# A change to a kernel

A Trainium2 kernel in Tile. Each change is traced through the code before it is run; then its result is given, and at the end why.

## The kernel

This version passes the check below. Parts that the changes do not touch are left out, as marked.

~~~python
from contextlib import ExitStack
import concourse.bass as bass
import concourse.tile as tile
from concourse import mybir
from concourse.masks import make_identity, make_upper_triangular
from concourse._compat import with_exitstack
F32 = mybir.dt.float32
I32 = mybir.dt.int32
U32 = mybir.dt.uint32
BF16 = mybir.dt.bfloat16
AF = mybir.ActivationFunctionType
ALU = mybir.AluOpType
AX = mybir.AxisListType
ET = mybir.EngineType
P = 128
HEAD_DIM = 16
LN_EPS = 1e-5
NORM_EPS = 1e-6
L2_EPS = 1e-12
GATE_EPS = 1e-9
CLAMPED = "the list is made on the chip and clamped to this range"
ORDERED = mybir.DependencyInfo(mybir.DependencyClass.NoSync, mybir.DependencyReason.SCHED_ONLY)
WRITTEN = mybir.DependencyInfo(mybir.DependencyClass.Sync, mybir.DependencyReason.DATA)
# ... lines 24 to 49 left out
):
    nc = tc.nc
    ctx.enter_context(tc.manual_schedule(engines={ET.PE, ET.SP, ET.DVE, ET.Activation}))
    B, S, D = x.shape
    E, _, F = w1.shape
    KD = D // P
    FC = F // P
    T = S // P
    NT = B * T
    H = P // HEAD_DIM
    VW = P + H
    NTOK = B * S
    CAP = NTOK
    NTILE = E * (CAP // P) + 1
    NSTEP = (2 * NTOK + E * (P - 1)) // P
    RA = B // 2
    NA = -(-(2 * RA * S - E * (P - 1)) // P)
    cpool = ctx.enter_context(tc.tile_pool(name="consts", bufs=1))
    dram = ctx.enter_context(tc.tile_pool(name="dram", bufs=1, space=bass.MemoryType.DRAM))
    w2pool = ctx.enter_context(tc.tile_pool(name="second", bufs=1))
    psum = ctx.enter_context(tc.tile_pool(name="psum", bufs=4, space=bass.MemoryType.PSUM))
    small = ctx.enter_context(tc.tile_pool(name="small", bufs=3))
    slots = dram.tile([NTILE, 2 * P], I32, name="slots")
    slot_rows = slots[:, :].rearrange("q (r c) -> (q r) c", c=2)
    rows_d = dram.tile([NTOK, D], F32, name="rows_d")
    out_rows = out.rearrange("b s d -> (b s) d")
    def ps(name):
        return psum.tile([P, 512], F32, tag="ps", name=name)
    def wide(name):
        return psum.tile([P, 512], F32, tag="wide", name=name)
    def const(name, shape, dtype=F32):
        return cpool.tile(shape, dtype, tag=name, name=name)
    def tokens(t, b):
        return t[S * b : S * (b + 1), :].rearrange("(s p) d -> p s d", p=P)
    x_rows = x.rearrange("b s d -> (b s) d")
    c_rows = cx.rearrange("b s d -> (b s) d")
    ident = const("ident", [P, P])
    make_identity(nc, ident)
    fpool = ctx.enter_context(tc.tile_pool(name="front", bufs=2))
    mpool = ctx.enter_context(tc.tile_pool(name="moe", bufs=2))
    def ft(tag, b, shape=None, bufs=2):
        return fpool.tile(shape or [P, T, D], F32, tag=tag, name=f"{tag}{b}", bufs=bufs)
    xs, cs = {}, {}
    def load(b):
        xs[b] = ft("x", b, bufs=4)
        cs[b] = ft("c", b, bufs=4)
        nc.sync.dma_start(xs[b], tokens(x_rows, b))
        (nc.sync if b else nc.scalar).dma_start(cs[b], tokens(c_rows, b))
    def weight_tile(name, n):
        return const(name, [P, KD, n])
    def fill(t, at, w, queue):
        queue.dma_start(t[:, :, at : at + w.shape[1]], w.rearrange("(k p) n -> p k n", p=P))
    load(0)
    zeros = const("zeros", [P, P])
    nc.vector.memset(zeros, 0.0)
    idle = ps("idle")
    for _ in range(8):
        nc.tensor.matmul(idle[:, 0:P], zeros, zeros, start=True, stop=True)
    mhalf = const("mhalf", [P, 2 * T])
    nc.gpsimd.memset(mhalf, -0.5)
    v_s = const("v", [P, T, KD, VW])
    nc.scalar.activation(
        v_s[:, :, :, P:VW], mhalf[:, 0:1, None, None].to_broadcast([P, T, KD, H]), AF.Exp,
        scale=0.0,
    )
    bq_c = const("bq_c", [P, KD])
    nc.gpsimd.dma_start(bq_c, bq.rearrange("(k p) -> p k", p=P))
    xwkv_s = weight_tile("xwkv_s", 2 * D)
    wq_s = weight_tile("wq_s", D)
    wkv_s = weight_tile("wkv_s", 2 * D)
    wo_s = weight_tile("wo_s", D)
    fill(xwkv_s, 0, xwk, nc.sync)
    fill(xwkv_s, D, xwv, nc.scalar)
    fill(wq_s, 0, wqT, nc.sync)
    fill(wkv_s, 0, wkT, nc.scalar)
    fill(wkv_s, D, wvT, nc.sync)
    bk_b = const("bk_b", [P, D])
    nc.gpsimd.dma_start(bk_b, bk.partition_broadcast(P))
    bv_b = const("bv_b", [P, D])
    nc.gpsimd.dma_start(bv_b, bv.partition_broadcast(P))
    load(1)
    n_b1 = E * FC
    n_rows = n_b1 + 2 * KD
    vrows = const("vrows", [n_rows, P])
    for i, v in enumerate((gamma, beta)):
        at = n_b1 + i * KD
        nc.gpsimd.dma_start(vrows[at : at + KD, :], v.rearrange("(k p) -> k p", p=P))
    nc.gpsimd.dma_start(vrows[0:n_b1, :], b1.rearrange("e (c p) -> (e c) p", p=P))
    bo_b = const("bo_b", [P, D])
    nc.gpsimd.dma_start(bo_b, bo.partition_broadcast(P))
    fill(wo_s, 0, woT, nc.sync)
    xwq_s = weight_tile("xwq_s", D)
    fill(xwq_s, 0, xwq, nc.sync)
    load(2)
    xwfc_s = weight_tile("xwfc_s", D)
    fill(xwfc_s, 0, xwfc, nc.sync)
    wg_s = weight_tile("wg_s", E)
    fill(wg_s, 0, wgT, nc.sync)
    headsx = const("headsx", [P, VW])
    triu = const("triu", [P, P])
# ... lines 150 to 157 left out
    before = const("before", [P, NT + 1, E], BF16)
    eye8 = const("eye8", [P, E])
    slot0 = const("slot0", [P, E])
    steps_f = const("steps_f", [1, NSTEP])
    upto = const("upto", [1, E, E])
    def iota_f(t, shape, pattern, base=0):
        ti = const(t.name + "_i", shape, I32)
        nc.gpsimd.iota(ti, pattern=pattern, base=base, channel_multiplier=0)
        nc.vector.tensor_copy(t, ti)
    def masks():
        blocks = [[-HEAD_DIM, H], [0, HEAD_DIM]]
        nc.gpsimd.memset(headsx[:, 0:P], 0.0)
        nc.gpsimd.affine_select(
            out=headsx[:, 0:P], in_=headsx[:, 0:P], compare_op=ALU.is_gt, fill=1.0,
            base=1 - HEAD_DIM, pattern=blocks, channel_multiplier=1,
        )
        nc.gpsimd.affine_select(
            out=headsx[:, 0:P], in_=headsx[:, 0:P], compare_op=ALU.is_ge, fill=0.0,
            base=0, pattern=blocks, channel_multiplier=1,
        )
        nc.vector.tensor_copy(
            headsx[:, P:VW], headsx[:, 0:P].rearrange("p (h c) -> p h c", c=HEAD_DIM)[:, :, 0]
        )
    def tables():
        make_upper_triangular(nc, triu, val=1.0, diag=False)
        nc.vector.tensor_copy(triu_h, triu)
        nc.gpsimd.memset(ones_h, 1.0)
        nc.gpsimd.memset(before[:, 0, :], 0.0)
        iota_f(eye8, [P, E], [[1, E]])
        nc.vector.tensor_scalar_mul(slot0, eye8, float(CAP))
        iota_f(steps_f, [1, NSTEP], [[1, NSTEP]])
        nc.vector.tensor_tensor(
            upto,
            eye8[0:1, :, None].to_broadcast([1, E, E]),
            eye8[0:1, None, :].to_broadcast([1, E, E]),
            ALU.is_ge,
        )
        nc.gpsimd.iota(
            pay[:, :, :, 0], pattern=[[P, NT], [0, 2]], base=0, channel_multiplier=1
        )
        nc.vector.tensor_copy(tok, pay[:, 0:T, 0, 0])
        iota_f(back, [P, P], [[-1, P]], P - 1)
        for t in range(T):
            nc.vector.tensor_tensor(
                tok_e[:, t],
                eye8[:, :, None].to_broadcast([P, E, E]),
                eye8[:, None, :].to_broadcast([P, E, E]),
                ALU.is_equal,
            )
            nc.vector.tensor_scalar_mul(tok_e[:, t], tok_e[:, t], tok[:, t : t + 1])
    def empty_slots():
        nc.gpsimd.memset(pads, 0)
        nc.gpsimd.memset(spare, 0)
        nc.gpsimd.iota(pads[:, :, 0], pattern=[[1, P]], base=0, channel_multiplier=0)
        nc.sync.dma_start(slots[0 : NTILE - 1, :], pads[:, :, :].rearrange("p r c -> p (r c)"))
        nc.sync.dma_start(
            slots[NTILE - 1 : NTILE, :], pads[0:1, :, :].rearrange("p r c -> p (r c)")
        )
# ... lines 216 to 220 left out
    def vector_columns():
        p = ps("pv")
        nc.tensor.transpose(p[:, 0:n_rows], vrows, ident[0:n_rows, 0:n_rows])
        nc.vector.tensor_copy(vcols, p[:, 0:n_rows])
    def query_bias():
        nc.vector.tensor_scalar_add(bq1, bq_c, 1.0)
        nc.vector.tensor_scalar_mul(bqn, bq_c, -1.0)
    gwg = const("gwg", [P, KD, E])
    glog = const("glog", [P, E])
    beta_w = const("beta_w", [P, KD, P])
    def gate_weights():
        for k in range(KD):
            nc.vector.tensor_scalar_mul(gwg[:, k, :], wg_s[:, k, :], gamma_c[:, k : k + 1])
            nc.vector.tensor_copy(
                beta_w[:, k, :], beta_c[:, k : k + 1].to_broadcast([P, P])
            )
    def gate_row():
        p = ps("pglog")
        for k in range(KD):
            nc.tensor.matmul(
                p[:, 0:E], beta_w[:, k, :], wg_s[:, k, :], start=(k == 0), stop=(k == KD - 1)
            )
        nc.vector.tensor_copy(glog, p[:, 0:E])
    behind = []
    def in_turn(ins):
        for name in behind:
            tc.add_manual_dep(ins.ins, name, ORDERED, reason="in the order of the source")
        behind[:] = [ins.ins.name]
    def stats(src, name):
        st = small.tile([P, T, 6], F32, tag="st", name=f"st_{name}")
        mv = small.tile([P, T, 2], F32, tag="mv", name=f"mv_{name}")
        for t in range(T):
            nc.vector.bn_stats(st[:, t, :], src[:, t, :])
            nc.vector.bn_aggr(mv[:, t, :], st[:, t, :])
        return mv
    def inverse_root(dst, src):
        n = src.shape[1]
        in_turn(nc.gpsimd.tensor_tensor(dst, src, mhalf[:, 0:n], ALU.pow))
    def norm_apply(dst, src, mv, rs):
        for t in range(T):
            nc.vector.tensor_scalar(
                dst[:, t, :], src[:, t, :], mv[:, t, 0:1], rs[:, t : t + 1],
                op0=ALU.subtract, op1=ALU.mult,
            )
    def norm_root(src, name):
        mv = stats(src, name)
        ve = small.tile([P, T], F32, tag="ve", name=f"ve_{name}")
        nc.vector.tensor_scalar_add(ve, mv[:, :, 1], LN_EPS)
        rs = small.tile([P, T], F32, tag="rs", name=f"rs_{name}")
        inverse_root(rs, ve)
        return mv, rs
    def inverse_length(ss, name):
        n = small.tile([P, T], F32, tag="l2n", name=f"l2n_{name}")
        in_turn(nc.gpsimd.tensor_scalar_max(n, ss, L2_EPS * L2_EPS))
        r = small.tile([P, T], F32, tag="l2r", name=f"l2r_{name}")
        inverse_root(r, n)
        return r
    def turned(src, name):
        p = ps(name)
        for k in range(KD):
            for t in range(T):
                at = k * S + t * P
                nc.tensor.transpose(p[:, at : at + P], src[:, t, k * P : (k + 1) * P], ident)
        return p.rearrange("p (k s) -> p k s", k=KD)
    def project(p, srcT, w, width, t):
        for k in range(KD):
            nc.tensor.matmul(
                p[:, 0:width], srcT[:, k, t * P : (t + 1) * P], w[:, k, 0:width],
                start=(k == 0), stop=(k == KD - 1),
            )
    def halves(p):
        return p.rearrange("p (t d) -> p t d", t=T)
    def first_stats(st):
        b = st["b"]
        st["n1"] = norm_root(xs[b], f"a{b}")
    def first_norm(st):
        b = st["b"]
        mv, rs = st["n1"]
        off = small.tile([P, T], F32, tag="off", name=f"off{b}")
        nc.vector.scalar_tensor_tensor(off, mv[:, :, 0], -1.0, rs, op0=ALU.mult, op1=ALU.mult)
        st["h"] = ft("h1", b, bufs=1)
        for t in range(T):
            nc.scalar.activation(
                st["h"][:, t, :], xs[b][:, t, :], AF.Identity,
                bias=off[:, t : t + 1], scale=rs[:, t : t + 1],
            )
    def residual(st):
        b = st["b"]
        in_turn(nc.gpsimd.tensor_tensor(
            xs[b], xs[b], bo_b[:, None, :].to_broadcast([P, T, D]), ALU.add
        ))
    def turn_context(st):
        b = st["b"]
        st["cT"] = ft("cT", b, [P, KD, S], bufs=1)
        nc.scalar.copy(st["cT"], turned(cs[b], f"ptc{b}"))
    def turn_normed(st):
        b = st["b"]
        st["hT"] = ft("hT", b, [P, KD, S], bufs=1)
        nc.scalar.copy(st["hT"], turned(st["h"], f"pth{b}"))
    def context(st, t):
# ... lines 321 to 323 left out
        if t == 0:
            st["ssk"] = small.tile([P, T], F32, tag="ssk", name=f"ssk{b}")
            st["vx"] = ft("tmp", f"vx{b}", bufs=2)
            st["prod"] = ft("prod", b, bufs=1)
        junk = fpool.tile([P, D], BF16, tag="junk", name=f"junkk{b}{t}", bufs=1)
# ... lines 329 to 333 left out
        if t + 1 == T:
            st["rn"] = inverse_length(st["ssk"], f"k{b}")
    def queries(st):
        b = st["b"]
        p = st["pq"] = ps(f"pq{b}").rearrange("p (m s) -> p m s", m=KD)
# ... lines 339 to 349 left out
        nc.scalar.activation(ex, ex, AF.Exp, scale=-1.0)
    def lift_queries(st):
        st["qT"] = ft("qT", st["b"], [P, KD, S])
        for m in range(KD):
            nc.vector.scalar_tensor_tensor(
                st["qT"][:, m, :], st["pq"][:, m, :], bq1[:, m : m + 1], st["exq"][:, m, :],
                op0=ALU.add, op1=ALU.max,
            )
    def keys(st, t):
        b = st["b"]
        p = wide(f"pkv{b}_{t}")
# ... lines 361 to 369 left out
        )
    def key_powers(st):
        ex = st["exk"] = ft("tmp", f"exk{st['b']}", bufs=2)
        nc.scalar.activation(ex, st["k"], AF.Relu, scale=-1.0)
        nc.scalar.activation(ex, ex, AF.Exp, scale=-1.0)
    def lift_keys(st):
        nc.vector.scalar_tensor_tensor(
            st["k"], st["k"], 1.0, st["exk"], op0=ALU.add, op1=ALU.max
        )
    def state(st):
        b = st["b"]
        whole = st["pstate"] = ps(f"pstate{b}")
# ... lines 382 to 392 left out
    def context_sum(st):
        b = st["b"]
        p = st["pstate"][:, KD * VW : KD * VW + KD]
        for m in range(KD):
            for t in range(T):
                nc.tensor.matmul(
                    p[:, m : m + 1], st["prod"][:, t, m * P : (m + 1) * P], st["rn"][:, t : t + 1],
                    start=(t == 0), stop=(t == T - 1),
                )
        st["kv"] = small.tile([P, KD], F32, tag="kvc", name=f"kvc{b}")
        nc.vector.tensor_copy(st["kv"], p)
    def attend(st):
        b = st["b"]
        st["o"] = ft("o", b, bufs=1)
        st["pat"] = []
        for t in range(T):
            p = ps(f"pat{b}_{t}")[:, 0 : KD * VW].rearrange("p (m c) -> p m c", m=KD)
            st["pat"].append(p)
            for m in range(KD):
                nc.tensor.matmul(
                    p[:, m, :], st["qT"][:, m, t * P : (t + 1) * P], st["kvz"][:, m, :],
                    start=True, stop=True,
                )
    def attended(st):
        b = st["b"]
        for t, p in enumerate(st["pat"]):
            den = small.tile([P, KD, H], F32, tag="den", name=f"den{b}_{t}")
            nc.vector.tensor_scalar_add(den, p[:, :, P:VW], NORM_EPS)
            nc.vector.reciprocal(den, den)
            nc.vector.tensor_tensor(
                st["o"][:, t, :].rearrange("p (m h c) -> p m h c", m=KD, h=H),
                p[:, :, 0:P].rearrange("p m (h c) -> p m h c", h=H),
                den[:, :, :, None].to_broadcast([P, KD, H, HEAD_DIM]),
                ALU.mult,
            )
    def turn_attended(st):
        b = st["b"]
        st["oT"] = ft("turned", f"oT{b}", [P, KD, S])
        nc.scalar.copy(st["oT"], turned(st["o"], f"pto{b}"))
    def attention_out(st):
        b = st["b"]
        p = st["po"] = halves(ps(f"po{b}"))
        for t in range(T):
            project(p[:, t, :], st["oT"], wo_s, D, t)
    def second_stats(st):
        b = st["b"]
        st["x1"] = ft("x1", b, bufs=1)
        nc.vector.tensor_tensor(st["x1"], st["po"], xs[b], ALU.add)
        st["n2"] = norm_root(st["x1"], f"b{b}")
    def second_norm(st):
        b = st["b"]
        st["h2"] = ft("h2", b, bufs=1)
        norm_apply(st["h2"], st["x1"], *st["n2"])
    def add_context(st, drain=False):
        b = st["b"]
        st["xc"] = ft("xc", b)
        if drain:
            nc.vector.tensor_tensor(st["xc"], st["x1"], cs[b], ALU.add)
        else:
            in_turn(nc.gpsimd.tensor_tensor(st["xc"], st["x1"], cs[b], ALU.add))
    def turn_second(st):
        b = st["b"]
        st["x2T"] = ft("turned", f"x2T{b}", [P, KD, S])
        nc.scalar.copy(st["x2T"], turned(st["h2"], f"pt2{b}"))
    def cross_queries(st):
        b = st["b"]
        p = halves(ps(f"pq2{b}"))
        for t in range(T):
            project(p[:, t, :], st["x2T"], xwq_s, D, t)
        st["q2"] = ft("q2", b, bufs=1)
        nc.scalar.copy(st["q2"], p)
        ss = small.tile([P, T], F32, tag="ssq", name=f"ssq{b}")
        junk = fpool.tile([P, D], BF16, tag="junk", name=f"junkq{b}", bufs=1)
        for t in range(T):
            nc.scalar.activation(junk, p[:, t, :], AF.Square, accum_out=ss[:, t : t + 1])
        st["rq"] = inverse_length(ss, f"q{b}")
    def turn_queries(st):
        b = st["b"]
        p = turned(st["q2"], f"ptq{b}")
        st["q2T"] = ft("turned", f"q2T{b}", [P, KD, S])
        for m in range(KD):
            nc.scalar.activation(
                st["q2T"][:, m, :], p[:, m, :], AF.Copy, scale=st["kv"][:, m : m + 1]
            )
    def cross_out(st):
        b = st["b"]
        p = halves(ps(f"pfc{b}"))
        for t in range(T):
            project(p[:, t, :], st["q2T"], xwfc_s, D, t)
        x2 = st["x2"] = ft("x2", b)
        for t in range(T):
            nc.vector.scalar_tensor_tensor(
                x2[:, t, :], p[:, t, :], st["rq"][:, t : t + 1], st["xc"][:, t, :],
                op0=ALU.mult, op1=ALU.add,
            )
        mv = stats(x2, f"c{b}")
        ve = small.tile([P, 2, T], F32, tag="ve2", name=f"ve2_{b}")
        nc.vector.tensor_scalar(
            ve[:, 0, :], mv[:, :, 1], 1.0 + LN_EPS, LN_EPS * LN_EPS, op0=ALU.mult, op1=ALU.add
        )
        nc.vector.tensor_scalar_add(ve[:, 1, :], mv[:, :, 1], LN_EPS)
        rs = small.tile([P, 2, T], F32, tag="rs2", name=f"rs2_{b}")
        inverse_root(rs.rearrange("p a t -> p (a t)"), ve.rearrange("p a t -> p (a t)"))
        st["n4"] = mv, rs
    def last_norms(st):
        b = st["b"]
        mv, rs = st["n4"]
        st["h4"] = ft("h4", b, bufs=1)
        norm_apply(st["h4"], st["x2"], mv, rs[:, 0, :])
        nc.sync.dma_start(tokens(rows_d, b), st["h4"])
        sb = st["sb"] = small.tile([P, 2, T], F32, tag="sb", name=f"sb{b}")
        nc.vector.tensor_scalar_add(sb[:, 0, :], rs[:, 1, :], 1.0)
        nc.vector.scalar_tensor_tensor(
            sb[:, 1, :], mv[:, :, 0], -1.0, rs[:, 1, :], op0=ALU.mult, op1=ALU.mult
        )
    def base(st):
        b = st["b"]
        x3 = st["x2"]
        for t in range(T):
            nc.scalar.activation(
                x3[:, t, :], x3[:, t, :], AF.Identity,
                bias=st["sb"][:, 1, t : t + 1], scale=st["sb"][:, 0, t : t + 1],
            )
        bases.append(nc.sync.dma_start(tokens(out_rows, b), x3).ins.name)
    def turn_last(st):
        b = st["b"]
        st["h4T"] = ft("turned", f"h4T{b}", [P, KD, S])
        nc.scalar.copy(st["h4T"], turned(st["h4"], f"pt4{b}"))
    puts, bases, sums = [], [], []
    def named(st):
        def new(name, shape, dtype=F32):
            t = st[name] = small.tile(shape, dtype, tag=name, name=f"{name}{st['b']}")
            return t
        return new
    def logits(st):
        b = st["b"]
        p = st["plog"] = ps(f"plog{b}")[:, 0 : T * E].rearrange("p (t e) -> p t e", e=E)
        for t in range(T):
            project(p[:, t, :], st["h4T"], gwg, E, t)
    def choose(st):
        new = named(st)
        at = st["b"] * T
        lg = new("lg", [P, T, E])
        nc.vector.tensor_tensor(
# ... lines 537 to 556 left out
        for t in range(T):
            nc.vector.tensor_tensor(
                before[:, at + t + 1, :], before[:, at + t, :], both[:, t, :], ALU.add
            )
    def powers(st, beside_gelu):
        ex = st["ex"]
        if not beside_gelu:
            nc.scalar.activation(ex, ex, AF.Exp)
            return
        th = named(st)("th", [P, T, E])
        nc.scalar.activation(th, ex, AF.Tanh, scale=0.5)
        nc.vector.tensor_scalar(ex, th, -1.0, 1.0, op0=ALU.mult, op1=ALU.add)
        nc.vector.reciprocal(ex, ex)
        nc.vector.scalar_tensor_tensor(ex, th, 1.0, ex, op0=ALU.add, op1=ALU.mult)
    def gates(st):
        new = named(st)
        at = st["b"] * T
        ex = st["ex"]
        sums = new("sums", [P, 2, T])
        nc.vector.tensor_reduce(sums[:, 0, :], ex, axis=AX.X, op=ALU.add)
        nc.vector.tensor_reduce(sums[:, 1, :], ex[:, :, 0:2], axis=AX.X, op=ALU.add)
        nc.vector.scalar_tensor_tensor(
# ... lines 579 to 587 left out
    def rank(st):
        b = st["b"]
        at = b * T
        p = st["prank"] = ps(f"prank{b}")[:, 0 : T * E]
        nc.tensor.matmul(
            p, ones_h, before[:, at : at + T, :].rearrange("p t e -> p (t e)"),
            start=True, stop=False,
        )
        nc.tensor.matmul(
            p, triu_h, st["both"].rearrange("p t e -> p (t e)"), start=False, stop=True
        )
    def without(st):
        free = small.tile([P, T, E], BF16, tag="free", name="free")
# ... lines 601 to 609 left out
        st["at"] = mpool.tile([P, T, E, P], BF16, tag="w1", name="at", bufs=3)
        st["free"] = free
    def spread(st, t):
        nc.vector.tensor_tensor(
            st["at"][:, t],
            back[:, None, :].to_broadcast([P, E, P]),
            st["free"][:, t, :, None].to_broadcast([P, E, P]),
            ALU.is_equal,
        )
    def fill_spare(st):
        p = ps("pspare")
        for t in range(T):
            for e in range(E):
                nc.tensor.matmul(
                    p[0:E, 0:P], tok_e[:, t, e, :], st["at"][:, t, e, :],
                    start=(t == 0 and e == 0), stop=(t == T - 1 and e == E - 1),
                )
        nc.vector.tensor_copy(spare[:, :, 0], p[0:E, 0:P])
        nc.sync.dma_start(
            slots[0 : NTILE - 1, :].rearrange("(e q) c -> e q c", e=E)[:, 0, :],
            spare.rearrange("e r c -> e (r c)"),
        )
    def place(st):
        new = named(st)
        at = st["b"] * T
        hot = st["hot"]
        slot = new("slot", [P, T, E])
# ... lines 637 to 642 left out
        nc.vector.tensor_tensor(
            hot, hot, slot[:, :, None, :].to_broadcast([P, T, 2, E]), ALU.mult
        )
        pos = new("pos", [P, T, 2])
# ... lines 647 to 649 left out
    def put(st, *ts):
        at, posi = st["b"] * T, st["posi"]
        earlier = list(behind)
        behind.clear()
        for t in ts or range(T):
            for c in range(2):
                ins = nc.gpsimd.indirect_dma_start(
                    out=slot_rows,
                    out_offset=bass.IndirectOffsetOnAxis(ap=posi[:, t, c : c + 1], axis=0),
                    in_=pay[:, at + t, c, :], in_offset=None,
                ).ins
                tc.declare_no_dep(
                    ins, group="slots", reason="every token and choice has a slot of its own"
                )
                tc.add_to_no_dep_group("slots", ins)
                for name in earlier:
                    tc.add_manual_dep(ins, name, ORDERED, reason="in the order of the source")
                puts.append(ins.name)
                behind.append(ins.name)
    w2_s = w2pool.tile([P, E, FC, D], F32, tag="w2", name="w2_s")
    w2_flat = w2_s.rearrange("p e c d -> p (e c d)")
    w1_rows = w1.rearrange("e d f -> (e d) f")
    b2_flat = b2.rearrange("e d -> (e d)")
    def load_second(e):
        nc.sync.dma_start(w2_s[:, e], w2[e].rearrange("(c p) d -> p c d", p=P))
    def plan_steps(name, after_row, n, tiles_of):
        def new(what, shape, dtype=F32):
            return const(f"{what}_{name}", shape, dtype)
        pc = ps(f"pcount_{name}")
        nc.tensor.matmul(
            pc[:, 0:E], ones_h, before[:, (after_row + 1) * T, :], start=True, stop=True
        )
        tiles, first = tiles_of(pc[0:1, 0:E], new)
        ends = new("ends", [1, E])
        running(ends, tiles, new("cum", [1, E, E]))
        past = new("past", [1, n, E])
        nc.vector.tensor_tensor(
            past,
            steps_f[:, 0:n, None].to_broadcast([1, n, E]),
            ends[:, None, :].to_broadcast([1, n, E]),
            ALU.is_ge,
        )
        lists = new("lists", [1, 2, n])
        nc.vector.tensor_reduce(lists[:, 0, :], past, axis=AX.X, op=ALU.add)
        jump = new("jump", [1, E])
        nc.vector.tensor_scalar(jump, tiles, -1.0, float(CAP // P), op0=ALU.mult, op1=ALU.add)
        if first is not None:
            nc.vector.tensor_tensor(jump, jump, first, ALU.subtract)
            nc.vector.tensor_tensor(
                jump[:, 0 : E - 1], jump[:, 0 : E - 1], first[:, 1:E], ALU.add
            )
        nc.vector.tensor_tensor(past, past, jump[:, None, :].to_broadcast([1, n, E]), ALU.mult)
        nc.vector.tensor_reduce(lists[:, 1, :], past, axis=AX.X, op=ALU.add)
        if first is None:
            nc.vector.tensor_tensor(lists[:, 1, :], lists[:, 1, :], steps_f[:, 0:n], ALU.add)
        else:
            nc.vector.scalar_tensor_tensor(
                lists[:, 1, :], lists[:, 1, :], first[:, 0:1], steps_f[:, 0:n],
                op0=ALU.add, op1=ALU.add,
            )
        nc.vector.tensor_scalar_min(lists[:, 1, :], lists[:, 1, :], float(NTILE - 1))
        nc.vector.tensor_scalar_min(lists[:, 0, :], lists[:, 0, :], float(E - 1))
        if first is not None:
            nc.vector.tensor_tensor(total, ends[:, E - 1 : E], upto_a, ALU.add)
        plan = new("plan", [1, 2, n], I32)
        nc.vector.tensor_copy(plan, lists)
        return plan
    def running(dst, src, cum):
        nc.vector.tensor_tensor(cum, upto, src[:, None, :].to_broadcast([1, E, E]), ALU.mult)
        nc.vector.tensor_reduce(dst, cum, axis=AX.X, op=ALU.add)
    def in_tiles(count, extra, new, name):
        whole = new(f"{name}_i", [1, E], I32)
        nc.vector.tensor_scalar_add(whole, count, float(extra))
        nc.vector.tensor_single_scalar(whole, whole, 7, op=ALU.logical_shift_right)
        t = new(f"{name}_f", [1, E])
        nc.vector.tensor_copy(t, whole)
        return t
    used = const("used", [1, E])
    total = const("total", [1, 1], I32)
    upto_a = const("upto_a", [1, 1])
    nc.vector.memset(upto_a, float(NA))
    def full_tiles(count, new):
        full = in_tiles(count, 0, new, "full")
        nc_ends = new("fends", [1, E])
        running(nc_ends, full, new("fcum", [1, E, E]))
        nc.vector.tensor_tensor(used, full, nc_ends, ALU.subtract)
        nc.vector.tensor_scalar(used, used, float(NA), 0.0, op0=ALU.add, op1=ALU.max)
        nc.vector.tensor_tensor(used, used, full, ALU.min)
        return used, None
    def other_tiles(count, new):
        tiles = in_tiles(count, P - 1, new, "all")
        nc.vector.tensor_tensor(tiles, tiles, used, ALU.subtract)
        return tiles, used
    def said(s, which, engine):
        top = (E, NTILE)[which] - 1
        plan, at = (plans["a"], s) if s < NA else (plans["b"], s - NA)
        return nc.values_load(
            plan[0:1, which, at : at + 1], engines=[engine], min_val=0, max_val=top,
            skip_runtime_bounds_check_because=CLAMPED,
        )
    done = []
    plans, ids, xgs, w1s, b2s, ready, hidden, summed = ({} for _ in range(8))
    def fetch_slots(s):
        q_sp = said(s, 1, ET.SP)
        ids[s] = mpool.tile([P, 2], I32, tag="ids", name=f"ids{s}", bufs=16)
        got = nc.sync.dma_start(ids[s], slot_rows[bass.ds(q_sp * P, P), :])
        if s in (0, NA):
            for name in puts[0 : RA * T * 2] if s == 0 else puts:
                tc.add_manual_dep(got.ins, name, WRITTEN, reason="all slots are written")
    lent = {}
    def own(kind, s, make):
        if s < SURE:
            return make()
        if kind not in lent:
            lent[kind] = make()
        return lent[kind]
    def fetch_weights(s):
        e_sp = said(s, 0, ET.SP)
        w1s[s] = own(
            "w1", s, lambda: mpool.tile([P, KD, F], F32, tag="w1", name=f"w1_{s}", bufs=3)
        )
        nc.sync.dma_start(
            w1s[s], w1_rows[bass.ds(e_sp * D, D), :].rearrange("(k p) f -> p k f", p=P)
        )
        b2s[s] = own(
            "b2", s, lambda: mpool.tile([P, D], F32, tag="b2", name=f"b2_{s}", bufs=3)
        )
        nc.sync.dma_start(b2s[s], b2_flat[bass.ds(e_sp * D, D)].partition_broadcast(P))
    def reach(s):
        return RA * S if s < NA else NTOK
    def gather(s):
        xgs[s] = mpool.tile([P, D], F32, tag="xg", name=f"xg{s}", bufs=6)
        in_turn(nc.gpsimd.indirect_dma_start(
            out=xgs[s][:, :], out_offset=None, in_=rows_d[0 : reach(s), :],
            in_offset=bass.IndirectOffsetOnAxis(ap=ids[s][:, 0:1], axis=0),
        ))
    def turn(s):
        p = own("pt", s, lambda: ps(f"pt_{s}"))
        xg = xgs.pop(s)
        for k in range(KD):
            nc.tensor.transpose(p[:, k * P : (k + 1) * P], xg[:, k * P : (k + 1) * P], ident)
        ready[s] = own("xgT", s, lambda: mpool.tile([P, KD, P], F32, tag="xgT", name=f"xgT{s}"))
        for k in range(KD):
            nc.vector.tensor_scalar(
                ready[s][:, k, :], p[:, k * P : (k + 1) * P],
                gamma_c[:, k : k + 1], beta_c[:, k : k + 1], op0=ALU.mult, op1=ALU.add,
            )
    CHUNKS = [c for pair in zip(range(FC // 2), range(FC // 2, FC)) for c in pair]
    def hidden_tiles(s):
        if s < SURE:
            hT = mpool.tile([P, FC, P], F32, tag="hT", name=f"hT{s}")
            return [hT[:, c, :] for c in range(FC)]
        pair = [ft("x", f"hT{s}{i}", [P, FC // 2, P], bufs=4) for i in range(2)]
        return [pair[c // (FC // 2)][:, c % (FC // 2), :] for c in range(FC)]
    def first_chunk(s, c):
        if c == CHUNKS[0]:
            hT = own("hT", s, lambda: hidden_tiles(s))
            p = own("ph", s, lambda: [
                wide(f"ph_{s}_{i}").rearrange("p (c n) -> p c n", n=P) for i in range(2)
            ])
            hidden[s] = hT, p, said(s, 0, ET.Activation)
        hT, p, e_act = hidden[s]
        half, at = divmod(c, FC // 2)
        p = p[half][:, at, :]
        for k in range(KD):
            nc.tensor.matmul(
                p, w1s[s][:, k, c * P : (c + 1) * P], ready[s][:, k, :],
                start=(k == 0), stop=(k == KD - 1),
            )
        nc.scalar.activation(
            hT[c], p, AF.Gelu_apprx_tanh,
            bias=vcols[:, bass.ds(e_act * FC + c, 1)],
        )
    def second_chunk(s, c):
        if c == CHUNKS[0]:
            summed[s] = own("py", s, lambda: ps(f"py_{s}")), said(s, 0, ET.PE)
        p, e_pe = summed[s]
        nc.tensor.matmul(
            p[:, 0:D], hidden[s][0][c], w2_flat[:, bass.ds((e_pe * FC + c) * D, D)],
            start=(c == CHUNKS[0]), stop=(c == CHUNKS[-1]),
        )
    def add_out(s):
        p, _ = summed.pop(s)
        del hidden[s]
        y = mpool.tile([P, D], F32, tag="y", name=f"y{s}")
        nc.vector.tensor_tensor(y, p[:, 0:D], b2s.pop(s), ALU.add)
        yg = mpool.tile([P, D], F32, tag="yg", name=f"yg{s}", bufs=3)
        nc.scalar.activation(yg, y, AF.Copy, scale=ids[s][:, 1:2].bitcast(F32))
        add = nc.gpsimd.indirect_dma_start(
            out=out_rows[0 : reach(s), :],
            out_offset=bass.IndirectOffsetOnAxis(ap=ids.pop(s)[:, 0:1], axis=0),
            in_=yg[:, :], in_offset=None, compute_op=ALU.add,
        )
        in_turn(add)
        sums.append(add.ins.name)
    SURE = NSTEP - 3
    SLOTS, ROWS, WEIGHTS = 5, 3, 2
    def steps(first, last):
        got = max(NA, first + ROWS)
        for s in range(first, last + 1):
            if s + WEIGHTS < last and s > first:
                fetch_weights(s + WEIGHTS)
            while 5 <= s and got <= min(s + SLOTS, last - 1):
                fetch_slots(got)
                got += 1
            if s + ROWS < last:
                gather(s + ROWS)
            for j, c in enumerate(CHUNKS):
                if s == SURE - 1 and j == 2:
                    seldom()
                took = 0.0
                if s < last:
                    first_chunk(s, c)
                    took += 0.44
                if s > first:
                    second_chunk(s - 1, c)
                    took += 0.43
                if j == FC - 3 and s + 1 < last:
                    turn(s + 1)
                    took += 0.22
                if j + 1 < FC:
                    yield took
            if s > first:
                add_out(s - 1)
            done.append(s)
            yield took
    def seldom():
        n_steps = nc.values_load(
            total[0:1, 0:1], min_val=0, max_val=NSTEP,
            skip_runtime_bounds_check_because=CLAMPED,
        )
        with tc.If(n_steps > SURE):
            for s in range(SURE, NSTEP):
                fetch_slots(s)
            for s in range(SURE, NSTEP):
                gather(s)
            for s in range(SURE, NSTEP):
                fetch_weights(s)
                turn(s)
                for c in CHUNKS:
                    first_chunk(s, c)
                for c in CHUNKS:
                    second_chunk(s, c)
                add_out(s)
    work = steps(0, SURE)
    def meanwhile(us):
        while us > 0.2:
            took = next(work, None)
            if took is None:
                return
            us -= took
    def step_end():
        at = len(done)
        while len(done) == at:
            next(work)
    rows = [{"b": b} for b in range(B)]
    def run(stage, b, *args):
        if 0 <= b < B:
            stage(rows[b], *args)
    seconds = [[], [0], [1, 2], [3, 4], [5, 6], [7], [], []]
    run(first_stats, 0)
    run(turn_context, 0)
    run(first_norm, 0)
    query_bias()
    run(context, 0, 0)
    run(turn_normed, 0)
    run(context, 0, 1)
    run(first_stats, 1)
    run(queries, 0)
    run(residual, 0)
    run(lift_queries, 0)
    run(first_norm, 1)
    run(keys, 0, 0)
    run(keys, 0, 1)
    run(turn_normed, 1)
    run(key_powers, 0)
    vector_columns()
    run(queries, 1)
    masks()
    tables()
    empty_slots()
    run(lift_keys, 0)
    run(turn_context, 1)
    load(3)
    for i in range(1, B):
        if i > 1:
            run(turn_context, i)
            run(turn_normed, i)
        run(choose, i - 3)
        run(state, i - 1)
        run(turn_second, i - 2)
        run(powers, i - 3, False)
        run(add_context, i - 2)
        if i == 4:
            put(rows[0], 0)
        run(gates, i - 3)
        if i > 1:
            run(first_stats, i + 1)
            run(queries, i)
        run(residual, i)
        run(cross_queries, i - 2)
        run(context_sum, i - 1)
        if i > 1:
            run(lift_queries, i)
        run(rank, i - 3)
        run(attend, i - 1)
        if i == 3:
            without(rows[0])
        run(place, i - 3)
        if i > 3:
            run(put, i - 3)
        if i > 1:
            run(first_norm, i + 1)
        run(attended, i - 1)
        if i - 3 == RA - 1:
            plans["a"] = plan_steps("a", RA - 1, NA, full_tiles)
            for s in range(3):
                fetch_slots(s)
        if i - 3 == RA:
            for s in range(3, NA):
                fetch_slots(s)
        if i == 1:
            run(lift_queries, 1)
            run(first_stats, 2)
            run(first_norm, 2)
        run(turn_queries, i - 2)
        run(keys, i, 0)
        if i == 2:
            gate_row()
        if i == 3:
            spread(rows[0], 0)
        run(cross_out, i - 2)
        if i == B - 1:
            gather(0)
            gather(1)
        run(turn_attended, i - 1)
        run(keys, i, 1)
        run(key_powers, i)
        if i == 3:
            spread(rows[0], 1)
        run(last_norms, i - 2)
        if i == 4:
            put(rows[0], 1)
        run(attention_out, i - 1)
        run(second_stats, i - 1)
        run(lift_keys, i)
        run(base, i - 2)
        run(context, i, 0)
        run(turn_last, i - 2)
        if i == 3:
            fill_spare(rows[0])
        run(second_norm, i - 1)
        run(context, i, 1)
        if i == 1:
            gate_weights()
        run(logits, i - 2)
        if i + 3 < B:
            load(i + 3)
        for e in seconds[i]:
            load_second(e)
        if i - 3 == RA - 1:
            fetch_weights(0)
    gather(2)
    p, q = B - 2, B - 1
    run(choose, p - 1)
    run(state, q)
    run(turn_second, p)
    run(powers, p - 1, True)
    run(gates, p - 1)
    turn(0)
    fetch_weights(1)
    run(rank, p - 1)
    run(cross_queries, p)
    run(context_sum, q)
    meanwhile(0.8)
    run(attend, q)
    run(place, p - 1)
    run(put, p - 1)
    run(attended, q)
    run(add_context, p, True)
    run(turn_queries, p)
    meanwhile(1.7)
    run(cross_out, p)
    run(turn_attended, q)
    meanwhile(0.8)
    run(attention_out, q)
    run(last_norms, p)
    run(second_stats, q)
    fetch_weights(2)
    meanwhile(2.5)
    run(turn_last, p)
    run(base, p)
    meanwhile(0.8)
    run(second_norm, q)
    run(logits, p)
    run(turn_second, q)
    run(choose, p)
    run(powers, p, True)
    meanwhile(1.7)
    run(cross_queries, q)
# ... lines 1050 to 1052 left out
    run(put, p)
    run(add_context, q, True)
    meanwhile(1.7)
    run(turn_queries, q)
# ... lines 1057 to 1064 left out
    run(choose, q)
    run(powers, q, True)
    run(gates, q)
    meanwhile(3.5)
    run(rank, q)
    run(place, q)
    run(put, q)
    step_end()
    plans["b"] = plan_steps("b", B - 1, NSTEP - NA, other_tiles)
    meanwhile(1e6)
    nc_last = nc.gpsimd.memset(mhalf, 0.0)
    tc.add_manual_dep(nc_last.ins, sums[-1], WRITTEN, reason="the last rows are added")
_A, _X, _F = "L0_attn_", "L0_xattn_", "L0_ffn_"
_INS = [
    ("x", False), ("ctx_1024", False),
    (_A + "Wq", True), (_A + "bq", False), (_A + "Wk", True), (_A + "bk", False),
    (_A + "Wv", True), (_A + "bv", False), (_A + "Wo", True), (_A + "bo", False),
    (_X + "Wq", False), (_X + "Wk", False), (_X + "Wv", False), (_X + "Wfc", False),
    (_F + "gamma", False), (_F + "beta", False), (_F + "Wg", True),
    (_F + "W1", False), (_F + "b1", False), (_F + "W2", False), (_F + "b2", False),
]
def kernel(**inputs):
# ... lines 1087 to 1091 left out
    for name, turned in _INS:
        a = _np.asarray(inputs[name])
        a = _np.ascontiguousarray(a.T if turned else a)
        arrays[f"in_{name}_dram"] = a
        args.append(
            nc.dram_tensor(
# ... lines 1098 to 1101 left out
    args.append(nc.dram_tensor("out_0_dram", shape, F32, kind="ExternalOutput").ap())
    with tile.TileContext(nc) as tc:
        decoder_kernel(tc, *args)
    r = _run(nc, [arrays], core_ids=[0])
    return r.results[0]["out_0_dram"]
~~~

## The check

Each version is built for the chip and then run in the instruction-level simulator with its race detector on. The run must end, and the outputs must be finite and agree with the reference within bounds. A version can fail by a data race, a semaphore race, a deadlock, NaN or inf, wrong values, a read of memory that it has not written, or a refusal by the build. The simulator fills memory that was never written with NaN and refuses most reads of bytes that still belong to an earlier tile. Tile gives a tile its slot at its first write; tiles of one tag take their slots in the order in which the code first writes them, while other ready work may be reordered; a deadlock over slots is found when the kernel is built.

## Change 1, to the kernel above

~~~diff
--- before.py
+++ after.py
@@ -102,9 +102,11 @@
     load(0)
     zeros = const("zeros", [P, P])
     nc.vector.memset(zeros, 0.0)
-    idle = ps("idle")
-    for _ in range(8):
-        nc.tensor.matmul(idle[:, 0:P], zeros, zeros, start=True, stop=True)
+    def idle(n):
+        p = ps("idle")
+        for _ in range(n):
+            nc.tensor.matmul(p[:, 0:P], zeros, zeros, start=True, stop=True)
+    idle(8)
     mhalf = const("mhalf", [P, 2 * T])
     nc.gpsimd.memset(mhalf, -0.5)
     v_s = const("v", [P, T, KD, VW])
@@ -518,7 +520,7 @@
         b = st["b"]
         st["h4T"] = ft("turned", f"h4T{b}", [P, KD, S])
         nc.scalar.copy(st["h4T"], turned(st["h4"], f"pt4{b}"))
-    puts, bases, sums = [], [], []
+    puts, bases = [], []
     def named(st):
         def new(name, shape, dtype=F32):
             t = st[name] = small.tile(shape, dtype, tag=name, name=f"{name}{st['b']}")
@@ -680,6 +682,7 @@
             pc[:, 0:E], ones_h, before[:, (after_row + 1) * T, :], start=True, stop=True
         )
         tiles, first = tiles_of(pc[0:1, 0:E], new)
+        yield
         ends = new("ends", [1, E])
         running(ends, tiles, new("cum", [1, E, E]))
         past = new("past", [1, n, E])
@@ -691,6 +694,7 @@
         )
         lists = new("lists", [1, 2, n])
         nc.vector.tensor_reduce(lists[:, 0, :], past, axis=AX.X, op=ALU.add)
+        yield
         jump = new("jump", [1, E])
         nc.vector.tensor_scalar(jump, tiles, -1.0, float(CAP // P), op0=ALU.mult, op1=ALU.add)
         if first is not None:
@@ -713,7 +717,7 @@
             nc.vector.tensor_tensor(total, ends[:, E - 1 : E], upto_a, ALU.add)
         plan = new("plan", [1, 2, n], I32)
         nc.vector.tensor_copy(plan, lists)
-        return plan
+        plans[name] = plan
     def running(dst, src, cum):
         nc.vector.tensor_tensor(cum, upto, src[:, None, :].to_broadcast([1, E, E]), ALU.mult)
         nc.vector.tensor_reduce(dst, cum, axis=AX.X, op=ALU.add)
@@ -748,7 +752,8 @@
             skip_runtime_bounds_check_because=CLAMPED,
         )
     done = []
-    plans, ids, xgs, w1s, b2s, ready, hidden, summed = ({} for _ in range(8))
+    plans, ids, xgs, w1s, b2s, ready, hidden, summed, ygs = ({} for _ in range(9))
+    late = const("late", [P, 3, D])
     def fetch_slots(s):
         q_sp = said(s, 1, ET.SP)
         ids[s] = mpool.tile([P, 2], I32, tag="ids", name=f"ids{s}", bufs=16)
@@ -828,21 +833,28 @@
             p[:, 0:D], hidden[s][0][c], w2_flat[:, bass.ds((e_pe * FC + c) * D, D)],
             start=(c == CHUNKS[0]), stop=(c == CHUNKS[-1]),
         )
-    def add_out(s):
+    def gate_of(s):
+        return ids[s][:, 1:2].bitcast(F32)
+    def scale_bias(s):
+        nc.scalar.activation(b2s[s], b2s[s], AF.Copy, scale=gate_of(s))
+    def sum_out(s):
         p, _ = summed.pop(s)
         del hidden[s]
-        y = mpool.tile([P, D], F32, tag="y", name=f"y{s}")
-        nc.vector.tensor_tensor(y, p[:, 0:D], b2s.pop(s), ALU.add)
-        yg = mpool.tile([P, D], F32, tag="yg", name=f"yg{s}", bufs=3)
-        nc.scalar.activation(yg, y, AF.Copy, scale=ids[s][:, 1:2].bitcast(F32))
-        add = nc.gpsimd.indirect_dma_start(
+        if s < SURE:
+            ygs[s] = mpool.tile([P, D], F32, tag="yg", name=f"yg{s}", bufs=3)
+        nc.vector.scalar_tensor_tensor(
+            ygs[s], p[:, 0:D], gate_of(s), b2s.pop(s), op0=ALU.mult, op1=ALU.add
+        )
+    def add_out(s):
+        in_turn(nc.gpsimd.indirect_dma_start(
             out=out_rows[0 : reach(s), :],
             out_offset=bass.IndirectOffsetOnAxis(ap=ids.pop(s)[:, 0:1], axis=0),
-            in_=yg[:, :], in_offset=None, compute_op=ALU.add,
-        )
-        in_turn(add)
-        sums.append(add.ins.name)
+            in_=ygs.pop(s), in_offset=None, compute_op=ALU.add,
+        ))
     SURE = NSTEP - 3
+    FORK = SURE - 4
+    for s in range(SURE, NSTEP):
+        ygs[s] = late[:, s - SURE, :]
     SLOTS, ROWS, WEIGHTS = 5, 3, 2
     def steps(first, last):
         got = max(NA, first + ROWS)
@@ -854,43 +866,56 @@
                 got += 1
             if s + ROWS < last:
                 gather(s + ROWS)
+            rare = SURE + s - FORK
+            if SURE <= rare + 4 < NSTEP:
+                fetch_slots(rare + 4)
+            if SURE <= rare + 3 < NSTEP:
+                gather(rare + 3)
+            if s == FORK - 2:
+                nc.vector.memset(late, 0.0)
+            seconds_at = 0
             for j, c in enumerate(CHUNKS):
-                if s == SURE - 1 and j == 2:
+                if s == FORK and j == 2:
                     seldom()
+                if j == 3 and SURE <= rare < NSTEP:
+                    add_out(rare)
                 took = 0.0
                 if s < last:
                     first_chunk(s, c)
                     took += 0.44
-                if s > first:
-                    second_chunk(s - 1, c)
-                    took += 0.43
+                for c in CHUNKS[seconds_at : seconds_at + (2 if s == last - 1 else 1)]:
+                    if s > first:
+                        second_chunk(s - 1, c)
+                        took += 0.43
+                    seconds_at += 1
+                if s > first and j == 1:
+                    scale_bias(s - 1)
+                if s > first and seconds_at == FC:
+                    seconds_at += 1
+                    sum_out(s - 1)
+                    add_out(s - 1)
                 if j == FC - 3 and s + 1 < last:
                     turn(s + 1)
                     took += 0.22
                 if j + 1 < FC:
                     yield took
-            if s > first:
-                add_out(s - 1)
             done.append(s)
             yield took
     def seldom():
         n_steps = nc.values_load(
-            total[0:1, 0:1], min_val=0, max_val=NSTEP,
-            skip_runtime_bounds_check_because=CLAMPED,
+            total[0:1, 0:1], engines=[ET.PE, ET.DVE, ET.Activation, ET.SP],
+            min_val=0, max_val=NSTEP, skip_runtime_bounds_check_because=CLAMPED,
         )
         with tc.If(n_steps > SURE):
-            for s in range(SURE, NSTEP):
-                fetch_slots(s)
-            for s in range(SURE, NSTEP):
-                gather(s)
             for s in range(SURE, NSTEP):
                 fetch_weights(s)
                 turn(s)
+                scale_bias(s)
                 for c in CHUNKS:
                     first_chunk(s, c)
                 for c in CHUNKS:
                     second_chunk(s, c)
-                add_out(s)
+                sum_out(s)
     work = steps(0, SURE)
     def meanwhile(us):
         while us > 0.2:
@@ -924,17 +949,38 @@
     run(turn_normed, 1)
     run(key_powers, 0)
     vector_columns()
+    run(turn_context, 1)
     run(queries, 1)
     masks()
     tables()
     empty_slots()
     run(lift_keys, 0)
-    run(turn_context, 1)
     load(3)
-    for i in range(1, B):
-        if i > 1:
-            run(turn_context, i)
-            run(turn_normed, i)
+    run(state, 0)
+    run(lift_queries, 1)
+    run(keys, 1, 0)
+    run(context_sum, 0)
+    run(attend, 0)
+    run(residual, 1)
+    run(attended, 0)
+    run(keys, 1, 1)
+    run(first_stats, 2)
+    run(turn_attended, 0)
+    run(context, 1, 0)
+    run(key_powers, 1)
+    run(first_norm, 2)
+    run(attention_out, 0)
+    run(second_stats, 0)
+    run(lift_keys, 1)
+    run(context, 1, 1)
+    run(second_norm, 0)
+    gate_weights()
+    load(4)
+    for e in seconds[1]:
+        load_second(e)
+    for i in range(2, B):
+        run(turn_context, i)
+        run(turn_normed, i)
         run(choose, i - 3)
         run(state, i - 1)
         run(turn_second, i - 2)
@@ -943,14 +989,12 @@
         if i == 4:
             put(rows[0], 0)
         run(gates, i - 3)
-        if i > 1:
-            run(first_stats, i + 1)
-            run(queries, i)
+        run(first_stats, i + 1)
+        run(queries, i)
         run(residual, i)
         run(cross_queries, i - 2)
         run(context_sum, i - 1)
-        if i > 1:
-            run(lift_queries, i)
+        run(lift_queries, i)
         run(rank, i - 3)
         run(attend, i - 1)
         if i == 3:
@@ -958,20 +1002,14 @@
         run(place, i - 3)
         if i > 3:
             run(put, i - 3)
-        if i > 1:
-            run(first_norm, i + 1)
+        run(first_norm, i + 1)
         run(attended, i - 1)
         if i - 3 == RA - 1:
-            plans["a"] = plan_steps("a", RA - 1, NA, full_tiles)
-            for s in range(3):
-                fetch_slots(s)
+            plan = plan_steps("a", RA - 1, NA, full_tiles)
+            next(plan)
         if i - 3 == RA:
             for s in range(3, NA):
                 fetch_slots(s)
-        if i == 1:
-            run(lift_queries, 1)
-            run(first_stats, 2)
-            run(first_norm, 2)
         run(turn_queries, i - 2)
         run(keys, i, 0)
         if i == 2:
@@ -982,12 +1020,19 @@
         if i == B - 1:
             gather(0)
             gather(1)
+        if i - 3 == RA - 1:
+            next(plan)
         run(turn_attended, i - 1)
         run(keys, i, 1)
         run(key_powers, i)
         if i == 3:
             spread(rows[0], 1)
         run(last_norms, i - 2)
+        if i - 3 == RA - 1:
+            for _ in plan:
+                pass
+            for s in range(3):
+                fetch_slots(s)
         if i == 4:
             put(rows[0], 1)
         run(attention_out, i - 1)
@@ -1000,8 +1045,6 @@
             fill_spare(rows[0])
         run(second_norm, i - 1)
         run(context, i, 1)
-        if i == 1:
-            gate_weights()
         run(logits, i - 2)
         if i + 3 < B:
             load(i + 3)
@@ -1070,10 +1113,9 @@
     run(place, q)
     run(put, q)
     step_end()
-    plans["b"] = plan_steps("b", B - 1, NSTEP - NA, other_tiles)
+    for _ in plan_steps("b", B - 1, NSTEP - NA, other_tiles):
+        pass
     meanwhile(1e6)
-    nc_last = nc.gpsimd.memset(mhalf, 0.0)
-    tc.add_manual_dep(nc_last.ins, sums[-1], WRITTEN, reason="the last rows are added")
 _A, _X, _F = "L0_attn_", "L0_xattn_", "L0_ffn_"
 _INS = [
     ("x", False), ("ctx_1024", False),
~~~

### Trace

1. Hunks in order.
 - `idle` becomes a function: one "ps" tile, PE matmuls.
 - `sums` leaves the lists.
 - `plan_steps` becomes a generator with two `yield`s and stores `plans[name]`.
 - `ygs` and `late = const("late", [P, 3, D])` are added.
 - `add_out` splits into `scale_bias` (ACT, b2 in place), `sum_out` (DVE, PSUM "ps" to "yg") and `add_out` (Pool DMA). Tag "y" goes.
 - `FORK = SURE - 4`.
 - In `steps`: rare-step fetches, gathers and adds move out of the If; `late` is zeroed; a second-chunk counter appears; `seldom()` moves from step SURE-1 to step FORK.
 - `seldom` loads its value on four engines and loses fetch, gather and add.
 - Pass i = 1 is unrolled and reordered; plan "a" is split; the tail memset goes.

2. Sizes. `halves` views 512 columns as T by D, and `turned` as KD by S. With `KD = D // P` and `T = S // P`, T*D = 512 with KD*S = 512 fits T = KD = 2, D = S = 256. `seconds` lists experts 0 to 7 and eight passes, so E = 8, B = 8. Then NTOK = 2048, NSTEP = 5112 // 128 = 39, RA = 4, NA = 9, SURE = 36, FORK = 32. The hidden size is not printed; FC = 4 is taken for illustration.

3. `idle` and the generator. `idle(8)` issues the same eight matmuls. For plan "a" (i = 6), the first `next` follows `put(3)`, the second follows the `run(cross_out, i - 2)` group, and the `for` drains it before `fetch_slots(0..2)`. `fetch_weights(0)` comes at the end of that pass, after `plans["a"]` exists. `used` is written in the first part, before `total` and plan "b". `puts[0 : RA * T * 2]` then holds all 16 names. These close.

4. The unrolled pass. For i = 1 all stages on rows -1 and -2 were no-ops, so only row 0, 1 and 2 stages remain, and each appears once. `prod` has bufs=1: `context(1, 0)` comes after `context_sum(0)`, its last printed reader. `h1` has bufs=1: `first_norm(2)` follows `turn_normed(1)`. `cT`: `turn_context(1)` follows `context(0, 1)`. Bodies of `context`, `queries`, `keys` and `state` are partly left out, so their PSUM use is not judged here.

5. The new arithmetic. `scale_bias` gives gate*b2; `sum_out` gives p*gate + gate*b2, equal to (p + b2)*gate. The gate is a [P, 1] SBUF operand, one PSUM tensor input, one SBUF tensor input: legal for VectorE. Does `sum_out` run before `scale_bias`? With FC = 4 and s = last-1, j = 1 brings `seconds_at` to 4, yet `scale_bias` stands above the `sum_out` test. At s = last the counter goes by one. The inner `c` shadows the outer one only after `first_chunk` used it. All right.

6. Rare indices. rare = s + 4. `fetch_slots(36..38)` runs at s = 28, 29, 30; `gather(36..38)` at s = 29, 30, 31; `add_out(36..38)` at s = 32, 33, 34, j = 3. ids precede gathers, and `late` is zeroed at s = 30, ahead of any `sum_out` in the If. If the branch is not taken, `late` is zero, and the plan clamps unused steps to tile NTILE-1, whose pad rows 0..127 are distinct, so zeros are added. Finite and harmless.

7. "xg", bufs=6. First writes go ..., 32, 36, 33, 37, 34, 38, 35. At s = 32 `gather(35)` needs the slot of 32, whose reader `turn(32)` was issued in step 31. Live then: 33, 34, 35, 36, 37, 38, exactly six. "ids", 16 slots: never more than about ten live. Both fit.

8. "w1", bufs=3, and the moved If. Does `fetch_weights(36)` inside `seldom` find a free slot? `own` with s >= SURE calls `make()` once and needs a fresh tile of tag "w1". In the old place, s = 35, weights 36 and up were never prefetched, w1_33 and w1_34 were finished, and only w1_35 lived. In the new place, step 32, `if s + WEIGHTS < last` holds, 34 < 36, so w1_34 is first written at the top of step 32. Live at j = 2:
 - w1_32: `first_chunk(32, c)` for the chunks at j = 2 and 3 is still to be issued, after `seldom()`.
 - w1_33: all its readers are in step 33.
 - w1_34: all its readers are in step 34.
 All three slots are taken. The lent tile must wait for w1_32's release, which depends on matmuls that stand behind the If on PE.

9. Could those matmuls overtake the If? `tc.manual_schedule(engines={ET.PE, ET.SP, ET.DVE, ET.Activation})` keeps PE in source order, and the If is one unit whose body has PE work that reads the lent w1 (`first_chunk(36, c)`). So: lent w1 write on SP waits for the release of w1_32; that waits for `first_chunk(32, ...)` at j = 2 and 3 on PE; those wait for the If; the If holds the lent write. A cycle, whatever FC is, since the readers at j = 2 always follow.

10. "b2", bufs=3, checked the same way. b2_34 is first written at the top of step 32 and needs the slot of b2_31. Its last reader is `sum_out(31)`, on DVE when `seconds_at == FC`, at j = FC-1, thus behind the If. SP reaches the If only after the b2_34 DMA, while DVE must pass the If's own `turn` and `sum_out(36)` work first. In ordinary steps this SP wait is harmless because nothing on DVE before `sum_out` needs SP's later work; with the If at j = 2 it closes a second cycle. The lent b2 tile would need yet another slot.

11. Remaining places. `late` adds 3072 bytes per partition and tag "y" frees 2048, if mpool's bufs=2 applies: growth of 1 KiB, total not formable. `values_load` on PE, DVE, Activation and SP covers the engines of the If body; Pool has no instruction left inside. `sums` has no printed reader left except the local tile in `gates`. The removed tail memset was a wait for the last add; the kernel-tail drain stays. Out-row adds remain in turn on Pool, and the DRAM overlap is tracked as before.

12. Weighing. The arithmetic, indices and xg slots close. The branch moved three steps forward into a region where the weight prefetch still fills all three "w1" slots and "b2" is oversubscribed, and the lent tiles have no slot until work behind the branch is done. That holds on every schedule with PE, SP and DVE in source order, and is met when the kernel is built, before any data is computed. The forecast is a deadlock over slots.

Verdict before the run: it deadlocks (chance of passing: 10 in 100).

### Result

The version deadlocked.

~~~text
DeadlockException: Deadlock detected!
Tile b2_34_4669 (needed by I-4670, InstDMACopy from kernel.py::782) is waiting for a slot of tag 'b2' of pool 'moe' (bufs=3); all of that tag's slots are held by b2_31_4441, b2_32_4520, b2_33_4600.
If the tiles on a line above must be live at the same time, raise bufs= for their tag or give some of them another tag.
  line 1145, in kernel: with tile.TileContext(nc) as tc:
~~~

## Trying a fix

Step 10 found it: `b2_34` cannot replace `b2_31`, whose `sum_out(31)` follows the If, with `b2_32` and `b2_33` live. The repair defers prefetch 34 past the If, which also frees the "w1" slot of steps 8 and 9; rare biases use `late`, needing no "b2" slot.

~~~diff
--- before.py
+++ after.py
@@ -777,7 +777,8 @@
             w1s[s], w1_rows[bass.ds(e_sp * D, D), :].rearrange("(k p) f -> p k f", p=P)
         )
-        b2s[s] = own(
-            "b2", s, lambda: mpool.tile([P, D], F32, tag="b2", name=f"b2_{s}", bufs=3)
-        )
+        if s < SURE:
+            b2s[s] = mpool.tile([P, D], F32, tag="b2", name=f"b2_{s}", bufs=3)
+        else:
+            b2s[s] = ygs[s]
         nc.sync.dma_start(b2s[s], b2_flat[bass.ds(e_sp * D, D)].partition_broadcast(P))
     def reach(s):
@@ -860,5 +861,5 @@
         got = max(NA, first + ROWS)
         for s in range(first, last + 1):
-            if s + WEIGHTS < last and s > first:
+            if s + WEIGHTS < last and s > first and s != FORK:
                 fetch_weights(s + WEIGHTS)
             while 5 <= s and got <= min(s + SLOTS, last - 1):
@@ -878,4 +879,5 @@
                 if s == FORK and j == 2:
                     seldom()
+                    fetch_weights(s + WEIGHTS)
                 if j == 3 and SURE <= rare < NSTEP:
                     add_out(rare)
~~~

At the If, w1_32 and w1_33 leave one slot for the lent tile, and the three live "b2" tiles need no fourth. Weights 34 wait only for the finished If and `sum_out(31)`. The bias is scaled and summed in place in `late`, elementwise, without added space. Tags "xgT", "wide" and "ps" appear to fit. Left-out lines and the reuse of lent slots after the If remain the main risk. Chance of passing: 80 in 100.

The patched version passed the check.

The run confirms that the build orders every tile and that the checked outputs agree; the patched version was not run on a chip. The patch cures the fault and keeps the early If. It gives up some of the prefetch of weights 34, which now follows the If, and adds order between them. The in-place bias in `late` and the deferral were not tested apart. Nothing printed shows whether the checked inputs make `n_steps > SURE` true, so the pass does not show that the values made inside the If are right.

## Why change 1 failed

Tile lets a tile wait for a slot until the accessors of an earlier holder are done, and `manual_schedule` keeps its listed engines in source order. SP, DVE and PE all have work inside this If, and the DVE and PE work there needs loads that SP issues there. A load in front of the If on SP must therefore not need a slot whose last reader stands behind that If on DVE or PE.

Before the change the load waited likewise, for `add_out(31)`, but `seldom()` sat in step 35. No prefetch remained there, and b2_33's slot was free for the rare tile.

On a chip. The build stops while the instructions are being ordered, so no program exists and nothing reaches a chip.

The trace in hindsight. Step 10 decided it: it takes the wait from the load to `sum_out(31)` and on to the If. Its count for the lent "b2" tile holds too: deferring the load alone would leave that tile without a slot.

Steps 8 and 9 found another cycle, on "w1"; likely real, but the build stopped at "b2", so no run shows it alone. The patched version has no such cycle, because w1_34 is first written after the If and the lent tile can take w1_31's slot.

Step 2's sizes were inferred, and FC = 4 was a guess; the name b2_34 agrees with FORK = 32. The pass of the patched version speaks against FC = 4: `turn(33)` would then be issued at j = 1, in front of the If, and with `bufs=2` the tiles xgT32 and xgT33 would leave the lent "xgT" tile no slot. Steps 8 to 10 do not need that value, since their readers follow j = 2 for a larger FC as well. Step 4 left the partly omitted stages unjudged. The order that steps 9 and 10 take from `manual_schedule` rests on its engine list; the result supports it.

To carry over. When a conditional block moves earlier in a software pipeline, list for each tag the tiles live at that point. Consider the engines that take part in the block and are kept in source order. Check that neither a prefetch that one of them issues before the block nor a tile first written inside it needs a slot whose last reader is issued after the block on such an engine.
